# A change to a kernel

A Trainium2 kernel in raw Bass. Each change is traced through the code before it is run; then its result is given, and at the end why.

## The inputs

From the reference program:

~~~python
kernel_name = 'mk_vit_tower_d1_tok_img768_r4_a7be16'
~~~

The reference program's inputs, by name, type and shape:

~~~text
x: float32 [64, 3, 224, 224]
L0_tok_ln1_g: float32 [768]
L0_tok_ln1_b: float32 [768]
L0_tok_W: float32 [768, 192]
L0_tok_b: float32 [192]
L0_tok_ln2_g: float32 [192]
L0_tok_ln2_b: float32 [192]
L0_attn_w_qkv: float32 [576, 192]
L0_attn_b_qkv: float32 [576]
L0_attn_w_proj: float32 [192, 192]
L0_attn_b_proj: float32 [192]
L0_ffn_ln1_g: float32 [192]
L0_ffn_ln1_b: float32 [192]
L0_ffn_in_w: float32 [576, 192]
L0_ffn_in_b: float32 [576]
L0_ffn_out_w: float32 [192, 192]
L0_ffn_out_b: float32 [192]
L0_ffn_mlp_w1: float32 [192, 768]
L0_ffn_mlp_b1: float32 [768]
L0_ffn_mlp_w2: float32 [768, 192]
L0_ffn_mlp_b2: float32 [192]
L0_ffn_ln2_g: float32 [192]
L0_ffn_ln2_b: float32 [192]
L0_ffn_gate_w: float32 [4, 192]
L0_ffn_gate_b: float32 [4]
L0_ffn_exp_w1: float32 [4, 192, 768]
L0_ffn_exp_b1: float32 [4, 768]
L0_ffn_exp_w2: float32 [4, 768, 192]
L0_ffn_exp_b2: float32 [4, 192]
~~~

## The kernel

This version passes the check below. Parts that the changes do not touch are left out, as marked.

~~~python
import itertools
from contextlib import ExitStack
import concourse.bass as bass
from concourse import mybir
ALU = mybir.AluOpType
ACT = mybir.ActivationFunctionType
AX = mybir.AxisListType
F32 = mybir.dt.float32
F16 = mybir.dt.float16
EPS = 1e-5
WSCALE = 16.0
RSQRT_OPS = 2
COUNT_NAMES = itertools.count()
def wait(eng, sem, value):
    if not isinstance(value, int) or value > 0:
        eng.wait_ge(sem, value)
# ... lines 17 to 20 left out
def waits(eng, *counts):
    with ExitStack() as ctx:
        known = []
        for sem, value in counts:
            if not isinstance(value, int):
                reg = ctx.enter_context(eng.register(f"count{next(COUNT_NAMES)}"))
                eng.reg_mov(reg, value)
                value = reg
            known.append((sem, value))
        for sem, value in known:
            wait(eng, sem, value)
def attention_phase(nc, name, src, res, dst, w_qkv, b_qkv, w_proj, b_proj, head_major, affine, heads=12, spent=None):
    n_tok, dim = src.shape
# ... lines 34 to 36 left out
    NU = n_tok // unit_t
# ... lines 38 to 58 left out
    with ExitStack() as ctx:
        def sb(label, shape, dt):
            return ctx.enter_context(nc.sbuf_tensor(f"{name}_{label}", shape, dt))
        def ps(label, shape, dt=F32):
            return ctx.enter_context(nc.psum_tensor(f"{name}_{label}", shape, dt))
        def sem(label):
            return ctx.enter_context(nc.semaphore(f"{name}_{label}"))
# ... lines 66 to 79 left out
        gcol = sb("gcol", [128, 2], F32)
        bcol = sb("bcol", [128, 2], F32)
# ... lines 82 to 117 left out
        w_in = sem("w_in")
# ... lines 119 to 127 left out
        xn_s = sem("xn_s")
# ... lines 129 to 146 left out
        st_s = sem("st_s")
# ... lines 148 to 158 left out
        out_s = sem("out_s")
        OUTS, NORM, REC = 4, 5, 64
        LAG = {"W": 5, "X": 4, "L": 3, "P": 2, "M": 1, "C": 0, "O": -1, "Y": -2, "Z": -3}
        USES = {
# ... lines 163 to 166 left out
        def last_reader(use, step):
            order = [u for u in USES if BANK[u] == BANK[use]]
            for back in range(1, 4 * len(order)):
                at = order.index(use) - back
                _, kind, s, per_unit, this = USES[order[at % len(order)]]
# ... lines 172 to 175 left out
        def steps(eng, body):
            def kinds(s):
                return {k for k, lag in LAG.items() if 0 <= s + lag < NU}
            first, last = 5, NU - 6
            pairs_n = max(0, (last - first + 1) // 2)
            for s in range(-5, min(first, NU + 3)):
                body(s, s % 2, kinds(s))
            stop = first + 2 * pairs_n
            if pairs_n > 0:
                with eng.Fori(0, pairs_n) as i:
                    body(2 * i + first, first % 2, set(LAG))
                    body(2 * i + first + 1, (first + 1) % 2, set(LAG))
            for s in range(stop, NU + 3):
                body(s, s % 2, kinds(s))
# ... lines 190 to 199 left out
        def _(sp):
# ... lines 201 to 209 left out
            else:
                sp.dma_start(wraw[:, :, 0:dim], w_rows).then_inc(w_in, 16)
                sp.dma_start(wraw[:, :, dim:256], w_rows[:, :, 128:dim]).then_inc(w_in, 16)
                sp.dma_start(bq[:], b_qkv[0:4 * rows_q].rearrange("(m p) -> p m", p=rows_q),
                             allow_slow_non_contiguous=True).then_inc(w_in, 16)
# ... lines 215 to 229 left out
            def step(s, par, kinds):
# ... lines 231 to 241 left out
                if "O" in kinds:
                    u, b = s - 1, (par + 1) % 2
                    waits(sp,
# ... lines 245 to 247 left out
                if "L" in kinds and twice:
                    u = s + 3
                    wait(sp, xx_s, 4 * (u + 1))
                    sp.dma_start(r_rows[:, bass.ds(u * 4, 4), :], xx[:]).then_inc(res_s, 16)
                if "C" in kinds:
                    place_maxima(s, par, 1)
                if "W" in kinds:
                    u, b = s + 5, (par + 1) % 2
                    waits(sp,
                          (xn_s, NORM * (u - 1)),
                          (stat_s, 4 * (u - 1) + 1),
                          *(((xx_s, 4 * (u - 1)),) if twice else ()))
                    sp.dma_start(xin[b][:], g_rows[:, bass.ds(u * 4, 4), :]).then_inc(x_in, 16)
                if "P" in kinds:
                    load_stacks(s + 2, par, 0, 0)
                if "O" in kinds:
                    u = s - 1
                    waits(sp,
# ... lines 266 to 270 left out
                if "O" in kinds:
                    u = s - 1
                    waits(sp,
# ... lines 274 to 282 left out
                if "O" in kinds:
                    u, b = s - 1, (par + 1) % 2
                    waits(sp,
                          (xo_s, OUTS * (u - 1) + 1),
                          *(((res_s, 16 * (u + 1)),) if twice else ()))
                    sp.dma_start(xres[b][:], r_rows[:, bass.ds(u * 4, 4), :]).then_inc(xres_s, 16)
            def store_parts(u, b, which):
                waits(sp,
                      (ql_s, 4 * u + 2 * which + 2),
                      *((stk_s[which][a], 32 * (u - 1)) for a in range(2)))
                for slot, t in enumerate((qkh, qkl, qkh) if which else (qkh, qkh, qkl)):
                    sp.dma_start(qk_scr[b, which, slot].rearrange("(m p) t -> p m t", p=rows_q),
                                 t[:, 2 * which:2 * which + 2, :]).then_inc(scr_s[which], 16)
            def load_stacks(u, b, a, which):
                cols = slice(a * tok, (a + 1) * tok)
                waits(sp,
                      (st_s, SLOTS * (u - 2) + (a + 1) * pairs),
                      (scr_s[which], 48 * (u + 1)),
                      (stk_s[which][a], 32 * u))
                rows = qk_scr[b, which, :, :, cols].rearrange("s (d p j) t -> j (s d) p t", j=2, d=hd)
                for j in range(2):
                    dest = (kst if which else qst)[b][64 * j:64 * j + STACK, :, a, 0:tok]
                    sp.dma_start(dest, rows[j]).then_inc(stk_s[which][a], 16)
            def place_maxima(u, b, a):
                waits(sp,
# ... lines 308 to 312 left out
            steps(sp, step)
            sp.wait_ge(out_s, 16 * NU)
# ... lines 315 to 317 left out
        def _(pool):
# ... lines 319 to 330 left out
            def step(s, par, kinds):
                if "X" in kinds:
                    u = s + 4
                    at, var = SCALE_OPS * u, mv[:, :, 1]
                    scale, shift = scales[par], shifts[par]
                    wait(pool, mv_s, 4 * (u + 1))
                    pool.tensor_tensor(scale[:, 0, :], var, eps[:], ALU.add).then_inc(scale_s, 1)
                    pool.wait_ge(scale_s, at + 1)
                    n = 1
                    if twice:
                        pool.tensor_tensor(scale[:, 1, :], scale[:, 0, :], eps[:], ALU.mult).then_inc(scale_s, 1)
                        pool.wait_ge(scale_s, at + 2)
                        pool.tensor_tensor(scale[:, 1, :], scale[:, 1, :], var, ALU.add).then_inc(scale_s, 1)
                        pool.wait_ge(scale_s, at + 3)
                        n = 2
                    pool.tensor_tensor(scale[:, 0:n, :], scale[:, 0:n, :],
                                       minus_half[:, 0:4 * n].rearrange("p (n t) -> p n t", n=n), ALU.pow).then_inc(scale_s, 1)
                    pool.wait_ge(scale_s, at + SCALE_OPS - 2)
                    for i in range(n):
                        ins = pool.tensor_tensor(shift[:, i, :], scale[:, i, :], mv[:, :, 0], ALU.mult)
                    ins.then_inc(scale_s, 1)
                    pool.wait_ge(scale_s, at + SCALE_OPS - 1)
                    pool.tensor_tensor(shift[:, 0:n, :], shift[:, 0:n, :],
                                       minus_one[:, 0:4 * n].rearrange("p (n t) -> p n t", n=n), ALU.mult).then_inc(scale_s, 1)
                    wait(pool, xt_s, 2 * u)
                    if twice:
                        wait(pool, res_s, 16 * u)
                    pool.wait_ge(scale_s, at + SCALE_OPS)
                    pool.tensor_tensor(settled[:], eps[:], eps[:], ALU.add)
                    for t in range(4):
                        pool.tensor_scalar(xn[:, t, 0:dim], xin[par][:, t, :], scale[:, n - 1, t:t + 1], shift[:, n - 1, t:t + 1],
                                           ALU.mult, ALU.add).then_inc(xn_s, 1)
                    pool.wait_ge(xn_s, NORM * u + 4)
                    pool.tensor_tensor(xn[:, :, dim:256], xn[:, :, 128:dim],
                                       ones[0:half_t, 0:tail].unsqueeze(1).to_broadcast([half_t, 4, tail]), ALU.mult).then_inc(xn_s, 1)
                    if twice:
                        for t in range(4):
                            pool.tensor_scalar(xx[:, t, :], xin[par][:, t, :], scale[:, 0, t:t + 1], shift[:, 0, t:t + 1],
                                               ALU.mult, ALU.add).then_inc(xx_s, 1)
                if "O" in kinds:
                    u, b = s - 1, (par + 1) % 2
                    wait(pool, pr_s, OUTS * (u - 1))
                    wait(pool, rec_s, REC * (u + 1))
                    for g in range(3):
                        pool.tensor_tensor(cn[b][:, g, :], ctxs[b][:, g, :], rec[:, g, :], ALU.mult).then_inc(cn_s, 1)
            steps(pool, step)
# ... lines 377 to 379 left out
        def _(act):
            act.wait_ge(w_in, 16 * n_w_loads)
# ... lines 382 to 384 left out
            else:
                act.wait_ge(consts, 9)
                for part in range(2):
                    act.mul(bspread[:, part, :], ones[:], bcol[:, part:part + 1]).then_inc(w_f, 1)
# ... lines 389 to 394 left out
            if affine is not None:
                act.wait_ge(w_f, 6)
                for part in range(2):
                    act.mul(wg[:, part, :], wf[:, part, :], gcol[:, part:part + 1]).then_inc(w_f, 1)
            def step(s, par, kinds):
                for k in range(SLOTS):
                    if k in (0, 2) and "O" in kinds:
                        context(s - 1, (par + 1) % 2, 4 + k // 2)
                    if "L" in kinds:
                        u, b = s + 3, (par + 1) % 2
                        if k in (4, 6):
                            high_part(u, b, k // 2 - 2)
                        if k in (9, 11):
                            high_rows(u, (k - 9) // 2)
                    if k in (4, 6, 8, 10) and "C" in kinds:
                        context(s, par, k // 2 - 2)
                    if k in (5, 7) and "P" in kinds:
                        high_rows(s + 2, (k - 1) // 2)
                    if "C" in kinds:
                        wait(act, pv_s, GROUPS * s + (k - PT) // 2 + 1)
                        wait(act, st_s, SLOTS * s + k + 1)
                        act.activation(pt[k % PT][:].rearrange("p j a t -> p j (a t)"), st_ps[0:half_t, :, 0:unit_t],
                                       ACT.Exp, scale=sm_scale).then_inc(exp_s, 1)
                    if k == 2 and "C" in kinds:
                        maxima_row(s, 1)
                    if k == 8 and "M" in kinds:
                        maxima_row(s + 1, 0)
            def high_rows(u, m):
                wait(act, scr_s[m // 2], 48 * u)
                wait(act, qk_s, 4 * u + m + 1)
                act.activation(qkh[:, m, :], misc[BANK[f"QK{m}"]][0:rows_q, 0:unit_t], ACT.Identity,
# ... lines 426 to 439 left out
            steps(act, step)
        @block.vector
        def _(dve):
# ... lines 443 to 458 left out
            if affine is not None:
                dve.wait_ge(b_ps, 1)
                dve.scalar_tensor_tensor(out=bq16[:], in0=bq[:], scalar=WSCALE, in1=misc[0][0:rows_q, 0:4],
                                         op0=ALU.mult, op1=ALU.add).then_inc(w_ok, 1)
                dve.wait_ge(b_ps, 2)
                dve.scalar_tensor_tensor(out=bv16[:].rearrange("p h d -> p (h d)"), in0=bv[:], scalar=WSCALE,
                                         in1=misc[1][0:half_t, 0:dim], op0=ALU.mult, op1=ALU.add).then_inc(w_ok, 1)
            def step(s, par, kinds):
                for k in range(SLOTS):
                    if k == 0 and "C" in kinds:
                        maxima(s, SLOTS - 1)
                    if k > 0 and "M" in kinds:
                        maxima(s + 1, k - 1)
                    if k == 0 and "C" in kinds:
                        negated_maxima(s, 1)
                    if k == 6 and "M" in kinds:
                        negated_maxima(s + 1, 0)
                    if k == 6 and "O" in kinds:
                        u = s - 1
                        wait(dve, is_s, 16 * u)
                        wait(dve, sum_s, 16 * (u + 1))
                        dve.reciprocal(inv[:], sums[:]).then_inc(inv_s, 1)
                    if k in (1, 4) and "M" in kinds:
                        values(s + 1, (par + 1) % 2, k // 4)
                    if k in (5, 7) and "P" in kinds:
                        low_rows(s + 2, (k - 1) // 2)
                    if "L" in kinds:
                        if k in (9, 11):
                            low_rows(s + 3, (k - 9) // 2)
                        if k in (3, 5):
                            low_part(s + 3, (par + 1) % 2, (k - 3) // 2)
                    if k in (2, 7, 9, 11) and "Y" in kinds:
                        out_rows(s - 2, par, {2: 0, 7: 1, 9: 2, 11: 3}[k])
                    if k == 10 and "W" in kinds:
                        statistics(s + 5, (par + 1) % 2, 0)
                    if "X" in kinds:
                        u = s + 4
                        if k == 0:
                            statistics(u, par, 2)
                        if k == 2:
                            wait(dve, scale_s, SCALE_OPS * u)
                            wait(dve, stat_s, 4 * (u + 1))
                            dve.memset(spacer[:], 0.0)
                            for t in range(4):
                                dve.bn_aggr(mv[:, t, :], stats[:, t, :]).then_inc(mv_s, 1)
# ... lines 504 to 511 left out
            def negated_maxima(u, a):
                wait(dve, mx_s, SLOTS * u + pairs * (a + 1))
                wait(dve, mt_s, 2 * u + a - 1)
                dve.tensor_scalar(negm[:, a], mx[:, a], -1.0 / MROW, None, ALU.mult).then_inc(nm_s, 1)
            def statistics(u, b, first):
                if first == 0:
                    wait(dve, mv_s, 4 * u)
                    wait(dve, x_in, 16 * (u + 1))
                for t in (first, first + 1):
                    dve.bn_stats(stats[:, t, :], xin[b][:, t, :]).then_inc(stat_s, 1)
            def low_part(u, b, part):
# ... lines 523 to 527 left out
                else:
                    dve.scalar_tensor_tensor(out=xl[b][:, 1, 0:unit_t], in0=xh[b][:, 1, 0:unit_t], scalar=lo_mask[:, 0:1],
                                             in1=turned, op0=ALU.mult, op1=ALU.add).then_inc(xl_s, 1)
            def low_rows(u, m):
                wait(dve, scr_s[m // 2], 48 * u)
                wait(dve, qh_s, 4 * u + m + 1)
                dve.scalar_tensor_tensor(out=qkl[:, m, :], in0=misc[BANK[f"QK{m}"]][0:rows_q, 0:unit_t],
                                         scalar=bq16[:, m:m + 1], in1=qkh[:, m, :],
                                         op0=ALU.add, op1=ALU.subtract).then_inc(ql_s, 1)
            def values(u, b, n):
# ... lines 538 to 541 left out
                for x in range(2):
                    ins = dve.tensor_tensor(vp[b][:, 2 * n + x, :, 0:hd], v[:, x], bv16[:], ALU.add)
                ins.then_inc(vp_s, 1)
            def out_rows(u, b, x):
                if x == 0:
                    wait(dve, out_s, 16 * (u - 1))
                    wait(dve, xres_s, 16 * (u + 1))
                wait(dve, pr_s, OUTS * u + x + 1)
                dve.scalar_tensor_tensor(out=xo[b][:, x, :], in0=pr_ps[0:half_t, 0:dim], scalar=1.0 / WSCALE,
                                         in1=xres[b][:, x, :], op0=ALU.mult, op1=ALU.add).then_inc(xo_s, 1)
            steps(dve, step)
        @block.tensor
        def _(pe):
            pe.wait_ge(consts, 9)
            pe.wait_ge(w_in, 16 * n_w_loads)
# ... lines 557 to 571 left out
            if affine is not None:
                for m in range(4):
                    cs = slice(m * rows_q, (m + 1) * rows_q)
                    pe.matmul(misc[0][0:rows_q, m:m + 1], wf[:, 0, cs], bcol[:, 0:1], start=True, stop=False)
                    ins = pe.matmul(misc[0][0:rows_q, m:m + 1], wf[0:tail, 1, cs], bcol[0:tail, 1:2], start=False, stop=True)
# ... lines 577 to 581 left out
            def step(s, par, kinds):
                def take(use):
                    last = last_reader(use, s)
                    if last is not None:
                        wait(pe, *last)
                    return misc[BANK[use]]
                for k in range(SLOTS):
                    if k in (0, 2) and "O" in kinds:
                        weighted_sums(s - 1, (par + 1) % 2, 4 + k // 2)
                    if k in (4, 6, 8, 10) and "C" in kinds:
                        weighted_sums(s, par, k // 2 - 2, 2 * s + 2 if k == 4 else 2 * s + 3 if k == 10 and "M" in kinds else None)
                    if k in (1, 3) and "M" in kinds:
                        values(take(f"V{k // 2}"), s + 1, (par + 1) % 2, k // 2)
                    if k in (5, 7) and "P" in kinds:
                        rows(take(f"QK{k // 2}"), s + 2, par, k // 2)
                    if k in (9, 11) and "L" in kinds:
                        rows(take(f"QK{k // 2 - 4}"), s + 3, (par + 1) % 2, k // 2 - 4)
                    if "C" in kinds:
                        scores(s, par, k)
                    if k == 0 and "C" in kinds:
                        turned_scores(s, par, SLOTS - 1)
                    if k > 0 and "M" in kinds:
                        turned_scores(s + 1, (par + 1) % 2, k - 1)
                    if k in (3, 5) and "L" in kinds:
                        turn_rows(take(f"T{k // 2 - 1}"), s + 3, k // 2 - 1)
                    if "Y" in kinds:
                        for g in {1: (0,), 2: (1, 2), 4: (0, 1), 5: (2,), 8: (0, 1), 9: (2,), 10: (0, 1), 11: (2,)}.get(k, ()):
                            project(s - 2, par, (0, 0, 0, 0, 1, 1, 1, 1, 2, 2, 3, 3)[k], g)
                    if k == 2 and "C" in kinds:
                        turn_maxima(s, 1)
                    if k == 8 and "M" in kinds:
                        turn_maxima(s + 1, 0)
            def scores(u, b, k):
# ... lines 615 to 624 left out
                ins.then_inc(st_s, 1)
# ... lines 626 to 638 left out
            def weighted_sums(u, b, g6, row=None):
                a, first = g6 // 3, 4 * g6
# ... lines 641 to 646 left out
                for kt in range(2):
                    for h4 in range(4):
                        h = (first + h4) % heads
                        ins = pe.matmul(pv_ps[32 * h4:32 * h4 + 32, 0:tok], vp[b][:, 2 * a + kt, h, :], pt[(first + h4) // 2 % PT][:, h4 % 2, kt, :],
                                        start=(kt == 0), stop=(kt == 1), tile_position=(0, 32 * h4))
                ins.then_inc(pv_s, 1)
            def rows(bank, u, b, m):
# ... lines 654 to 667 left out
            def turn_rows(bank, u, part):
                if part == 0:
                    wait(pe, xn_s, NORM * u + 4)
                else:
                    wait(pe, xn_s, NORM * (u + 1))
# ... lines 673 to 691 left out
                                start=(g == 0), stop=(g == 2))
                if g == 2:
                    ins.then_inc(pr_s, 1)
            steps(pe, step)
def products(pe, out, terms):
    for i, (lhs, rhs) in enumerate(terms):
        ins = pe.matmul(out, lhs, rhs, start=(i == 0), stop=(i == len(terms) - 1))
    return ins
def tokenize_phase(nc, img, dst, ln1_g, ln1_b, w, bias, ln2_g, ln2_b):
# ... lines 701 to 709 stand in the diff
    UPG = cols // 2
    NU = n_groups * UPG
    half = feats // 2
    assert n_img % G_IMG == 0 and KT % 2 == 0
    with ExitStack() as ctx:
        def sb(label, shape, dt):
            return ctx.enter_context(nc.sbuf_tensor(f"t_{label}", shape, dt))
        def ps(label, shape, dt=F32):
            return ctx.enter_context(nc.psum_tensor(f"t_{label}", shape, dt))
        def sem(label):
            return ctx.enter_context(nc.semaphore(f"t_{label}"))
        ident = sb("ident", [128, 128], F32)
        ones = sb("ones", [128, R], F32)
        wraw = sb("wraw", [128, KT, dim], F32)
        wf = sb("wf", [128, KT, dim], F32)
        wh = sb("wh", [128, KT, dim], F16)
        wl = sb("wl", [128, KT, dim], F16)
        gcol = sb("gcol", [128, KT], F32)
        bcol = sb("bcol", [128, KT], F32)
        g16 = sb("g16", [128, KT], F32)
        bspread = sb("bspread", [128, KT, R], F32)
# ... lines 731 to 736 left out
        g2 = sb("g2", [R, dim], F32)
        b2 = sb("b2", [R, dim], F32)
        rows = [sb(f"rows{i}", [R, chans, line], F32) for i in range(2)]
# ... lines 740 to 744 left out
        minus_half = sb("minus_half", [R, 2], F32)
        xn = [sb(f"xn{i}", [R, feats], F32) for i in range(2)]
        xh = [[sb(f"xh{i}{t}", [128, KT, R], F16) for t in range(2)] for i in range(2)]
        xl = [[sb(f"xl{i}{t}", [128, KT, R], F16) for t in range(2)] for i in range(2)]
        stats2 = sb("stats2", [R, 2, 6], F32)
        mv2 = [sb(f"mv2_{i}", [R, 2, 2], F32) for i in range(2)]
        spacer = sb("spacer", [R, 1], F32)
        minus_one = sb("minus_one", [R, 2], F32)
# ... lines 753 to 759 stand in the diff
        rows_in = sem("rows_in")
# ... lines 761 to 788 stand in the diff
            w_view = w.rearrange("(q c) e -> c q e", c=chans)
            per = feats // chans // 128
# ... lines 791 to 825 stand in the diff
            pool.memset(ones[:], 1.0).then_inc(consts, 1)
            pool.memset(eps[:], EPS).then_inc(consts, 1)
            pool.memset(minus_half[:], -0.5).then_inc(consts, 1)
            pool.memset(minus_one[:], -1.0).then_inc(consts, 1)
            pool.memset(eps2[:], EPS * WSCALE * WSCALE).then_inc(consts, 1)
            pool.memset(first_two[:], 0.0).then_inc(consts, 1)
            pool.memset(row_mask[:], 0.0).then_inc(consts, 1)
            pool.wait_ge(consts, 8)
            pool.memset(first_two[0:2, :], 1.0).then_inc(consts, 1)
            pool.wait_ge(consts, 9)
            pool.affine_select(out=row_mask[:], in_=row_mask[:], compare_op=ALU.not_equal, fill=-1.0, base=-1,
# ... lines 837 to 845 stand in the diff
                    wait(pool, rsqrt_s, RSQRT_OPS * (u + 1))
# ... lines 847 to 860 stand in the diff
                    wait(pool, rsqrt2_s, RSQRT_OPS * (u + 1))
# ... lines 862 to 881 stand in the diff
                        act.activation(xn[t][:].rearrange("r (a x) -> r a x", x=patch), patches(rows[gb], 2 * v + t), ACT.Identity,
                                       scale=rstd[b][:, t:t + 1], bias=shift[b][:, t:t + 1]).then_inc(xn_s, 1)
                    for t in range(2):
                        wait(act, tr_s, 2 * u + t + 1)
# ... lines 886 to 899 stand in the diff
            dve.tensor_copy(wh[:], wf[:]).then_inc(w_ok, 1)
            dve.wait_ge(w_ok, 2 + 2 * KT)
            dve.tensor_tensor(wl[:], wf[:], wh[:], ALU.subtract).then_inc(w_ok, 1)
            dve.wait_ge(bp_s, 1)
            dve.tensor_tensor(brow[:], yp[0][0:R, 0:dim], bias_row[:], ALU.add).then_inc(bp_s, 1)
            dve.wait_ge(bp_s, 2)
            dve.tensor_scalar(brow[:], brow[:], WSCALE, None, ALU.mult).then_inc(bp_s, 1)
            dve.wait_ge(bp_s, 3)
            dve.tensor_copy(brow_hi[:], brow[:]).then_inc(bp_s, 1)
            dve.wait_ge(bp_s, 4)
# ... lines 910 to 941 stand in the diff
                        dve.bn_stats(stats2[:, t, :], yp[b][0:R, t * dim:(t + 1) * dim]).then_inc(st2_s, 1)
                    wait(dve, st2_s, 2 * (u + 1))
# ... lines 944 to 950 stand in the diff
            for k in range(KT):
                ins = pe.matmul(yp[0][0:R, 0:dim], bspread[:, k, :], wraw[:, k, :], start=(k == 0), stop=(k == KT - 1))
            ins.then_inc(bp_s, 1)
# ... lines 954 to 960 stand in the diff
                        wait(pe, xn_s, 2 * u + t + 1)
                        wait(pe, xl_s, 2 * (u - 1) + t + 1)
                        for k in range(KT):
                            a, kk = divmod(k, KT // 2)
# ... lines 965 to 971 stand in the diff
                            wait(pe, yn_s, 2 * (u - 1))
                        ins = products(pe, yp[b][0:R, t * dim:(t + 1) * dim],
# ... lines 974 to 980 stand in the diff
    n_exp = experts[0].shape[0]
    NF = n_exp + 1
    P = 128
    T = 2 * P
    NU = n_tok // T
    CH = hid // P
    tail = dim - P
    MLP = n_exp
# ... lines 989 to 991 left out
    NT = 2 * NU + SPARE
# ... lines 993 to 1001 left out
    batch_of = [b for b in range(NB) for _ in range(sizes[b])]
# ... lines 1003 to 1009 left out
    with ExitStack() as ctx:
        def sb(label, shape, dt):
            return ctx.enter_context(nc.sbuf_tensor(f"f_{label}", shape, dt))
        def sem(label):
            return ctx.enter_context(nc.semaphore(f"f_{label}"))
# ... lines 1015 to 1018 left out
        before = sb("before", [P, P], F16)
# ... lines 1020 to 1031 left out
        gb = sb("gb", [P, n_exp], F32)
        below = sb("below", [P, n_exp, n_exp], F32)
        above = sb("above", [P, n_exp, n_exp], F32)
        gcol = sb("gcol", [P, 2], F32)
        bcol = sb("bcol", [P, 2], F32)
# ... lines 1037 to 1101 left out
        bank = [ctx.enter_context(nc.psum_tensor(f"f_bank{i}", [P, 512], F32)) for i in range(8)]
# ... lines 1103 to 1105 left out
        w_in = [sem(f"w_in{i}") for i in range(2)]
# ... lines 1107 to 1123 left out
        out_s = sem("out_s")
        st_s = sem("st_s")
        mv_s = sem("mv_s")
        rsqrt_s = sem("rsqrt_s")
        xn_s = sem("xn_s")
# ... lines 1129 to 1172 left out
        def _(sp):
            def load_weights(n):
# ... lines 1175 to 1177 left out
                sp.dma_start(w1f[n % 2][:, 0, :], w1s[f][0:P]).then_inc(w_in[n % 2], 16)
                for part in range(2):
                    sp.dma_start(w1f[n % 2][part * tail:(part + 1) * tail, 1, :], w1s[f][P:dim]).then_inc(w_in[n % 2], 16)
                sp.dma_start(w2f[n % 2][:], w2s[f].rearrange("(c p) e -> p c e", p=P)).then_inc(w_in[n % 2], 16)
# ... lines 1182 to 1191 left out
            for f in range(NF):
                sp.dma_start(b1c[:, f, :], b1s[f].rearrange("(c p) -> p c", p=P), allow_slow_non_contiguous=True).then_inc(small_in, 16)
                sp.dma_start(b2f[0:2, f, :], b2s[f].partition_broadcast(2)).then_inc(small_in, 16)
            sp.dma_start(graw[:], gate_w).then_inc(small_in, 16)
            sp.dma_start(gb[:], gate_b.partition_broadcast(P)).then_inc(small_in, 16)
            for col, vec in ((gcol, ln_g), (bcol, ln_b)):
                v = vec.rearrange("(p o) -> p o", o=1)
                sp.dma_start(col[:, 0:1], v[0:P]).then_inc(small_in, 16)
                for part in range(2):
                    sp.dma_start(col[part * tail:(part + 1) * tail, 1:2], v[P:dim]).then_inc(small_in, 16)
# ... lines 1202 to 1207 left out
            def store(u):
                wait(sp, acc_s, u + 1)
                wait(sp, out_s, 16 * u)
                sp.dma_start(o_rows[:, 2 * u:2 * u + 2, :], acc[u % 3][:]).then_inc(out_s, 16)
# ... lines 1212 to 1220 left out
            for e in range(n_exp):
                at = sp.value_load(pad_at[0:1, e:e + 1], min_val=0, max_val=n_exp * CAP - T)
                sp.dma_start(listed[bass.ds(at, T), :].rearrange("(t p) d -> p t d", p=P), padrows[:, e]).then_inc(pad_s, 16)
# ... lines 1224 to 1228 left out
            for i in range(NT):
# ... lines 1230 to 1232 left out
                sp.dma_start(xg[i % 3][:], listed[bass.ds(at, T), :].rearrange("(t p) d -> p t d", p=P)).then_inc(xg_s[i % 3], 16)
# ... lines 1234 to 1236 left out
        def _(pool):
# ... lines 1238 to 1271 left out
            def scatter(u):
                b = batch_of[u]
                wait(pool, idx_s, b + 1)
                for t in range(2):
                    for c in range(2):
                        j = 2 * t + c
                        wait(pool, sc_s[j], 16 * u)
                        pool.indirect_dma_start(listed, bass.IndirectOffsetOnAxis(ap=idx[b % 2][:, 2 * (u - first_unit[b]) + t, c:c + 1], axis=0),
                                                xr[:, 2 * (u % RING) + t, :], None).then_inc(sc_s[j], 16)
            done = 0
            for s in range(NU + 6):
                if 2 <= s < NU + 2:
# ... lines 1284 to 1286 left out
                    wait(pool, out_s, 16 * (u - 2))
                    pool.tensor_tensor(acc[u % 3][:], x4[u % 3][:], hres[u % 4][:], ALU.add).then_inc(acc_s, 1)
                    wait(pool, mv_s, 2 * (u + 1))
                    wait(pool, xn_s, XN * u)
# ... lines 1291 to 1297 left out
            pool.wait_ge(out_s, 16 * NU)
            for i in range(NT):
# ... lines 1300 to 1303 left out
                for t in range(2):
                    pool.indirect_dma_start(out, bass.IndirectOffsetOnAxis(ap=idg[i % 3][:, t:t + 1], axis=0), yo[i % 3][:, t, :], None,
                                            compute_op=ALU.add).then_inc(add_s[t], 16)
        @block.scalar
        def _(act):
# ... lines 1309 to 1313 left out
            def high_parts(n):
                f = LAYERS[n]
                act.wait_ge(w_in[n % 2], 16 * W_DMAS * (n // 2 + 1))
# ... lines 1317 to 1322 left out
            def hidden(u, pair):
# ... lines 1324 to 1328 left out
                for c in (2 * pair, 2 * pair + 1):
                    src = p1[q % 2][:, (c % 2) * T:(c % 2) * T + T]
                    act.activation(hh[u % 2][:, c, :], src, ACT.Gelu, bias=b1c[:, MLP, c:c + 1], scale=1.0 / WSCALE).then_inc(hh_s, 1)
                    act.activation(hf[pair][:, c % 2, :], src, ACT.Gelu, bias=b1c[:, MLP, c:c + 1], scale=1.0 / WSCALE).then_inc(hf_s, 1)
            def affine_tokens(u):
                wait(act, tm_s, u + 1)
                wait(act, pg_s, u)
                for part in range(2):
                    act.activation(xf[:, part, :], tm[:, part * T:(part + 1) * T], ACT.Identity,
                                   scale=gcol[:, part:part + 1], bias=bcol[:, part:part + 1]).then_inc(xf_s, 1)
# ... lines 1339 to 1359 left out
            def affine_rows(i):
                wait(act, tg_s, i + 1)
                wait(act, el_s, 2 * i)
                for part in range(2):
                    act.activation(xf[:, part, :], tg[i % 2][:, part * T:(part + 1) * T], ACT.Identity,
                                   scale=gcol[:, part:part + 1], bias=bcol[:, part:part + 1]).then_inc(ef_s, 1)
            def expert_hidden(i, pair, e):
# ... lines 1367 to 1369 left out
                for c in (2 * pair, 2 * pair + 1):
                    act.activation(hf[pair][:, c % 2, :], p1[q % 2][:, (c % 2) * T:(c % 2) * T + T], ACT.Gelu,
                                   bias=b1c[:, bass.ds(e, 1), c], scale=1.0 / WSCALE).then_inc(ehf_s, 1)
# ... lines 1373 to 1384 left out
        def _(dve):
# ... lines 1386 to 1392 left out
            dve.scalar_tensor_tensor(out=b2r[:], in0=b2h[:], scalar=row_mask[:, 0:1], in1=b2f[:],
                                     op0=ALU.mult, op1=ALU.add).then_inc(g_f, 1)
            dve.tensor_copy(id_col[:], ids[:, 0:4]).then_inc(g_f, 1)
            def low_parts(n):
                f = LAYERS[n]
                for j, (wf, wh, wl) in enumerate(((w1f[n % 2], w1h, w1l), (w2f[n % 2], w2h, w2l))):
                    dve.wait_ge(w_hi, 2 * n + j + 1)
                    dve.scalar_tensor_tensor(out=wl[:, f], in0=wf[:], scalar=WSCALE, in1=wh[:, f],
                                             op0=ALU.mult, op1=ALU.subtract).then_inc(w_lo, 1)
            def low_tokens(u):
# ... lines 1403 to 1405 left out
                dve.scalar_tensor_tensor(out=ml[u % 2][:, 1, :], in0=mh[u % 2][:, 1, :], scalar=lo_mask[:, 0:1], in1=tx[:, T:2 * T],
                                         op0=ALU.mult, op1=ALU.add).then_inc(ml_s, 1)
# ... lines 1408 to 1414 left out
            def residual(u):
                wait(dve, p2_s, 2 * (u + 1))
                wait(dve, acc_s, u - 2)
                wait(dve, xn_s, XN * (u - 2))
                wait(dve, x_in[u % 4], 48 * (u // 4 + 1))
                dve.scalar_tensor_tensor(out=x4[u % 3][:], in0=p2[u % 2][:, 0:2 * dim].rearrange("p (t d) -> p t d", t=2),
                                         scalar=1.0 / WSCALE, in1=xin[u % 4][:, :, 0:dim],
                                         op0=ALU.mult, op1=ALU.add).then_inc(x4_s, 1)
                dve.wait_ge(x4_s, u + 1)
                for t in range(2):
                    dve.bn_stats(stats[:, t, :], x4[u % 3][:, t, :]).then_inc(st_s, 1)
                wait(dve, rsqrt_s, RSQRT_OPS * u)
                dve.wait_ge(st_s, 2 * (u + 1))
# ... lines 1428 to 1430 left out
            def normed(u):
# ... lines 1432 to 1435 left out
                for t in range(2):
                    dve.tensor_scalar(xr[:, at + t, 0:dim], x4[u % 3][:, t, :], mv[:, t, 0:1], rstd[:, t:t + 1],
                                      ALU.subtract, ALU.mult).then_inc(xn_s, 1)
# ... lines 1439 to 1446 left out
            def choose(b):
                m, at = 2 * sizes[b], PRE * b
                four = [P, m, n_exp, n_exp]
                rows = lg[:, 0:m].unsqueeze(3).to_broadcast(four)
                cols = lg[:, 0:m].unsqueeze(2).to_broadcast(four)
# ... lines 1452 to 1545 left out
            steps = [P, n_exp, NT]
# ... lines 1547 to 1628 left out
        def _(pe):
# ... lines 1630 to 1654 left out
            def second_product(u, c):
                t, first = c // 3, 2 * (c % 3)
# ... lines 1657 to 1742 left out
            def expert_second(i, c, e):
                t, first = c // 3, 2 * (c % 3)
# ... lines 1745 to 1774 left out
    n_tok, dim = out.shape[0] * out.shape[1], out.shape[2]
    def scratch(label):
        return nc.dram_tensor(label, (n_tok, dim), F32, kind="Internal").ap()
# ... lines 1778 to 1810 left out
~~~

## The check

Each version is built for the chip and then run in the instruction-level simulator with its race detector on. The run must end, and the outputs must be finite and agree with the reference within bounds. A version can fail by a data race, a semaphore race, a deadlock, NaN or inf, wrong values, a read of memory that it has not written, or a refusal by the build. The simulator fills memory that was never written with NaN and refuses most reads of bytes that still belong to an earlier tile.

## Change 1, to the kernel above

~~~diff
--- before.py
+++ after.py
@@ -701,9 +701,13 @@
     n_img, chans, side, _ = img.shape
     patch = 16
     cols = side // patch
-    G_IMG = 8
-    R = G_IMG * cols
-    n_groups = n_img // G_IMG
+    G_IMG = 16
+    G_ROWS = cols // 2
+    R = G_IMG * G_ROWS
+    n_groups = 2 * n_img // G_IMG
+    PARTS = 4
+    N_LOADS = chans * PARTS
+    YN = 4
     feats, dim = w.shape
     KT = feats // 128
     line = patch * side
@@ -753,7 +757,7 @@
         rstd2 = [sb(f"rstd2_{i}", [R, 2], F32) for i in range(2)]
         shift2 = [sb(f"shift2_{i}", [R, 2], F32) for i in range(2)]
         eps2 = sb("eps2", [R, 2], F32)
-        yn = [sb(f"yn{i}", [R, 2, dim], F32) for i in range(2)]
+        yn = [sb(f"yn{i}", [R, 2, dim], F32) for i in range(YN)]
         turned = [ps(f"turned{i}", [128, 2, 512]) for i in range(2)]
         yp = [ps(f"yp{i}", [128, 512]) for i in range(2)]
         consts, w_in, w_ok, bp_s = sem("consts"), sem("w_in"), sem("w_ok"), sem("bp_s")
@@ -761,28 +765,21 @@
         st_s, mv_s, rsqrt_s, sh_s = sem("st_s"), sem("mv_s"), sem("rsqrt_s"), sem("sh_s")
         xn_s, tr_s, xh_s, xl_s = sem("xn_s"), sem("tr_s"), sem("xh_s"), sem("xl_s")
         yp_s, sh2_s, st2_s, mv2_s, rsqrt2_s, yn_s = (sem("yp_s"), sem("sh2_s"), sem("st2_s"), sem("mv2_s"), sem("rsqrt2_s"), sem("yn_s"))
-        aff, out_s = sem("aff"), sem("out_s")
+        aff, out_s = sem("aff"), [sem(f"out_s{i}") for i in range(YN)]
         LAG = {"A": 2, "B": 1, "C": 0, "D": -1}
-        BODY = 2 * UPG
-        def steps(eng, body):
-            def kinds(s):
-                return {k for k, lag in LAG.items() if 0 <= s + lag < NU}
-            first = 3
-            n = (NU - 2 - first) // BODY
-            for s in range(-2, first):
-                body(s, s, 0, kinds(s))
-            if n > 0:
-                with eng.Fori(0, n) as i:
-                    for c in range(first, first + BODY):
-                        body(BODY * i + c, c, i, set(LAG))
-            for s in range(first + BODY * max(n, 0), NU + 1):
-                body(s, s, 0, kinds(s))
-        def group(c, i, lag):
-            g, v = divmod(c + lag, UPG)
-            return 2 * i + g, g % 2, v
+        def steps(body):
+            for s in range(-2, NU + 1):
+                body(s, {k for k, lag in LAG.items() if 0 <= s + lag < NU})
         def patches(buf, col):
             return buf[:].rearrange("r c (l x) -> r (c l) x", l=patch)[:, :, col * patch:(col + 1) * patch]
-        out_rows = dst.rearrange("(r x) d -> r x d", x=cols)
+        out_rows = dst.rearrange("(i h x) d -> i h x d", h=cols, x=cols)
+        lines = patch // PARTS
+        def load(eng, g, which):
+            c, part = divmod(which, PARTS)
+            src = img[g // 2 * G_IMG:(g // 2 + 1) * G_IMG, c].rearrange("i (h l) x -> i h l x", l=patch)
+            src = src[:, g % 2 * G_ROWS:(g % 2 + 1) * G_ROWS, part * lines:(part + 1) * lines].rearrange("i h l x -> i h (l x)")
+            to = rows[g % 2][:, c, part * lines * side:(part + 1) * lines * side].rearrange("(i h) y -> i h y", i=G_IMG)
+            eng.dma_start(to, src).then_inc(rows_in, 16)
         block = ctx.enter_context(nc.Block())
         @block.sync
         def _(sp):
@@ -791,35 +788,32 @@
             for k in range(KT):
                 c, q = divmod(k, per)
                 sp.dma_start(wraw[:, k, :], w_view[c, q * 128:(q + 1) * 128, :]).then_inc(w_in, 16)
-                for col, vec in ((gcol, ln1_g), (bcol, ln1_b)):
-                    v = vec.rearrange("(q c) -> c q", c=chans)[c, q * 128:(q + 1) * 128].rearrange("(p o) -> p o", o=1)
-                    sp.dma_start(col[:, k:k + 1], v, allow_slow_non_contiguous=True).then_inc(w_in, 16)
+            for col, vec in ((gcol, ln1_g), (bcol, ln1_b)):
+                for c in range(chans):
+                    v = vec.rearrange("(q p c) -> c p q", c=chans, p=128)[c]
+                    sp.dma_start(col[:, c * per:(c + 1) * per], v, allow_slow_non_contiguous=True).then_inc(w_in, 16)
             for t, vec in ((bias_row, bias), (g2, ln2_g), (b2, ln2_b)):
                 sp.dma_start(t[:], vec.partition_broadcast(R)).then_inc(w_in, 16)
-            def load(g, b, images):
-                for j in images:
-                    src = img[bass.ds(g * G_IMG + j, 1)].rearrange("o c (h l) x -> (o h) c (l x)", l=patch)
-                    sp.dma_start(rows[b][j * cols:(j + 1) * cols], src).then_inc(rows_in, 16)
-            def step(s, c, i, kinds):
+            def step(s, kinds):
+                if "D" in kinds:
+                    u = s - 1
+                    g, v = divmod(u, UPG)
+                    wait(sp, aff, 2 * (u + 1))
+                    to = out_rows[g // 2 * G_IMG:(g // 2 + 1) * G_IMG, g % 2 * G_ROWS:(g % 2 + 1) * G_ROWS, 2 * v:2 * v + 2]
+                    sp.dma_start(to.rearrange("i h x d -> i h (x d)"),
+                                 yn[u % YN][:].rearrange("(i h) x d -> i h (x d)", i=G_IMG)).then_inc(out_s[u % YN], 16)
                 if "B" in kinds:
-                    g, gb, v = group(c, i, 1)
-                    if v < G_IMG // 2 and not (isinstance(g, int) and g + 1 >= n_groups):
+                    u = s + 1
+                    g, v = divmod(u, UPG)
+                    if v < 4 and g + 1 < n_groups:
                         if v == 0:
-                            waits(sp,
-                                  (xn_s, 2 * (s + 1)),
-                                  (st_s, 4 * (s + 1) + 1))
-                        else:
-                            wait(sp, xn_s, 2 * (s + 1))
-                        load(g + 1, 1 - gb, (2 * v, 2 * v + 1))
-                if "D" in kinds:
-                    g, gb, v = group(c, i, -1)
-                    waits(sp,
-                          (aff, 2 * (s - 1) + 2),
-                          (out_s, 16 * (s - 1)))
-                    sp.dma_start(out_rows[bass.ds(g * R, R), 2 * v:2 * v + 2, :], yn[(c - 1) % 2][:]).then_inc(out_s, 16)
-            load(0, 0, range(G_IMG))
-            steps(sp, step)
-            sp.wait_ge(out_s, 16 * NU)
+                            wait(sp, xn_s, 2 * u)
+                            wait(sp, st_s, 4 * u)
+                        for which in range(v * N_LOADS // 4, (v + 1) * N_LOADS // 4):
+                            load(sp, g + 1, which)
+            steps(step)
+            for i in range(YN):
+                sp.wait_ge(out_s[i], 16 * ((NU - i + YN - 1) // YN))
         @block.gpsimd
         def _(pool):
             pool.memset(ident[:], 0.0).then_inc(consts, 1)
@@ -837,9 +831,9 @@
                                pattern=[[0, 1]], channel_multiplier=1).then_inc(consts, 1)
             pool.affine_select(out=ident[:], in_=ident[:], compare_op=ALU.not_equal, fill=1.0, base=0,
                                pattern=[[-1, 128]], channel_multiplier=1).then_inc(consts, 1)
-            def step(s, c, i, kinds):
+            def step(s, kinds):
                 if "A" in kinds:
-                    u, b = s + 2, c % 2
+                    u, b = s + 2, s % 2
                     wait(pool, mv_s, 2 * (u + 1))
                     wait(pool, xn_s, 2 * (u - 1))
                     rsqrt(pool, rsqrt_s, u * RSQRT_OPS, mv[b][:, :, 1], rstd[b][:], eps[:], minus_half[:])
@@ -847,14 +841,8 @@
                     pool.tensor_tensor(shift[b][:], mv[b][:, :, 0], rstd[b][:], ALU.mult).then_inc(sh_s, 1)
                     wait(pool, sh_s, 2 * u + 1)
                     pool.tensor_tensor(shift[b][:], shift[b][:], minus_one[:], ALU.mult).then_inc(sh_s, 1)
-                if "D" in kinds:
-                    u, b = s - 1, (c - 1) % 2
-                    wait(pool, yn_s, 2 * (u + 1))
-                    pool.tensor_tensor(yn[b][:], yn[b][:], g2[:].unsqueeze(1).to_broadcast([R, 2, dim]), ALU.mult).then_inc(aff, 1)
-                    wait(pool, aff, 2 * u + 1)
-                    pool.tensor_tensor(yn[b][:], yn[b][:], b2[:].unsqueeze(1).to_broadcast([R, 2, dim]), ALU.add).then_inc(aff, 1)
                 if "C" in kinds:
-                    u, b = s, c % 2
+                    u, b = s, s % 2
                     wait(pool, mv2_s, 2 * (u + 1))
                     wait(pool, yn_s, 2 * (u - 1))
                     rsqrt(pool, rsqrt2_s, u * RSQRT_OPS, mv2[b][:, :, 1], rstd2[b][:], eps2[:], minus_half[:])
@@ -862,20 +850,29 @@
                     pool.tensor_tensor(shift2[b][:], mv2[b][:, :, 0], rstd2[b][:], ALU.mult).then_inc(sh2_s, 1)
                     wait(pool, sh2_s, 2 * u + 1)
                     pool.tensor_tensor(shift2[b][:], shift2[b][:], minus_one[:], ALU.mult).then_inc(sh2_s, 1)
-            steps(pool, step)
+                if "D" in kinds:
+                    u, b = s - 1, (s - 1) % YN
+                    wait(pool, yn_s, 2 * (u + 1))
+                    pool.tensor_tensor(yn[b][:], yn[b][:], g2[:].unsqueeze(1).to_broadcast([R, 2, dim]), ALU.mult).then_inc(aff, 1)
+                    wait(pool, aff, 2 * u + 1)
+                    pool.tensor_tensor(yn[b][:], yn[b][:], b2[:].unsqueeze(1).to_broadcast([R, 2, dim]), ALU.add).then_inc(aff, 1)
+            steps(step)
         @block.scalar
         def _(act):
-            act.wait_ge(w_in, 16 * (3 * KT + 3))
+            for which in range(N_LOADS):
+                load(act, 0, which)
+            act.wait_ge(w_in, 16 * (KT + 2 * chans + 3))
             act.mul(g16[:], gcol[:], WSCALE).then_inc(w_ok, 1)
             act.wait_ge(w_ok, 1)
             act.wait_ge(consts, 2)
             for k in range(KT):
                 act.mul(wf[:, k, :], wraw[:, k, :], g16[:, k:k + 1]).then_inc(w_ok, 1)
                 act.mul(bspread[:, k, :], ones[:], bcol[:, k:k + 1]).then_inc(w_ok, 1)
-            def step(s, c, i, kinds):
+            def step(s, kinds):
                 if "B" in kinds:
-                    u, b = s + 1, (c + 1) % 2
-                    _, gb, v = group(c, i, 1)
+                    u, b = s + 1, (s + 1) % 2
+                    g, v = divmod(u, UPG)
+                    gb = g % 2
                     for t in range(2):
                         wait(act, sh_s, 2 * (u + 1))
                         wait(act, tr_s, 2 * (u - 1) + t + 1)
@@ -886,14 +883,14 @@
                         wait(act, yp_s, u - 1)
                         act.copy(xh[b][t][:].rearrange("p (a k) r -> p a (k r)", a=2), turned[t][:, :, 0:KT // 2 * R]).then_inc(xh_s, 1)
                 if "D" in kinds:
-                    normalise(s - 1, (c - 1) % 2)
+                    normalise(s - 1, (s - 1) % 2)
             def normalise(u, b):
                 wait(act, sh2_s, 2 * (u + 1))
-                wait(act, out_s, 16 * (u - 1))
+                wait(act, out_s[u % YN], 16 * (u // YN))
                 for t in range(2):
-                    act.activation(yn[b][:, t, :], yp[b][0:R, t * dim:(t + 1) * dim], ACT.Identity,
+                    act.activation(yn[u % YN][:, t, :], yp[b][0:R, t * dim:(t + 1) * dim], ACT.Identity,
                                    scale=rstd2[b][:, t:t + 1], bias=shift2[b][:, t:t + 1]).then_inc(yn_s, 1)
-            steps(act, step)
+            steps(step)
         @block.vector
         def _(dve):
             dve.wait_ge(w_ok, 1 + 2 * KT)
@@ -910,32 +907,33 @@
             dve.wait_ge(consts, 11)
             dve.scalar_tensor_tensor(out=brow_parts[:], in0=brow_hi[:], scalar=row_mask[:, 0:1], in1=brow[:],
                                      op0=ALU.mult, op1=ALU.add).then_inc(bp_s, 1)
-            def step(s, c, i, kinds):
+            def step(s, kinds):
                 if "A" in kinds:
-                    u, b = s + 2, c % 2
-                    g, gb, v = group(c, i, 2)
-                    wait(dve, rows_in, 16 * G_IMG * (g + 1))
+                    u, b = s + 2, s % 2
+                    g, v = divmod(u, UPG)
+                    gb = g % 2
+                    wait(dve, rows_in, 16 * N_LOADS * (g + 1))
                     wait(dve, mv_s, 2 * u)
                     for t in range(2):
                         for h in range(2):
                             x = patches(rows[gb], 2 * v + t)[:, h * (half // patch):(h + 1) * (half // patch), :]
                             dve.bn_stats(stats[:, t, h, :], x).then_inc(st_s, 1)
                 if "A" in kinds:
-                    u, b = s + 2, c % 2
+                    u, b = s + 2, s % 2
                     wait(dve, sh_s, 2 * (u - 1))
                     wait(dve, st_s, 4 * (u + 1))
                     dve.memset(spacer[:], 0.0)
                     for t in range(2):
                         dve.bn_aggr(mv[b][:, t, :], stats[:, t]).then_inc(mv_s, 1)
                 if "B" in kinds:
-                    u, b = s + 1, (c + 1) % 2
+                    u, b = s + 1, (s + 1) % 2
                     for t in range(2):
                         wait(dve, xh_s, 2 * u + t + 1)
                         wait(dve, yp_s, u - 1)
                         dve.tensor_tensor(xl[b][t][:].rearrange("p (a k) r -> p a (k r)", a=2), turned[t][:, :, 0:KT // 2 * R],
                                           xh[b][t][:].rearrange("p (a k) r -> p a (k r)", a=2), ALU.subtract).then_inc(xl_s, 1)
                 if "C" in kinds:
-                    u, b = s, c % 2
+                    u, b = s, s % 2
                     wait(dve, yp_s, u + 1)
                     wait(dve, mv2_s, 2 * u)
                     for t in range(2):
@@ -944,7 +942,7 @@
                     dve.memset(spacer[:], 0.0)
                     for t in range(2):
                         dve.bn_aggr(mv2[b][:, t, :], stats2[:, t, :]).then_inc(mv2_s, 1)
-            steps(dve, step)
+            steps(step)
         @block.tensor
         def _(pe):
             pe.wait_ge(w_ok, 1 + 2 * KT)
@@ -954,7 +952,7 @@
             pe.wait_ge(bp_s, 5)
             pe.wait_ge(consts, 11)
             pe.wait_ge(w_ok, 3 + 2 * KT)
-            def step(s, c, i, kinds):
+            def step(s, kinds):
                 if "B" in kinds:
                     u = s + 1
                     for t in range(2):
@@ -965,7 +963,7 @@
                             ins = pe.transpose(turned[t][:, a, kk * R:(kk + 1) * R], xn[t][:, k * 128:(k + 1) * 128], ident[0:R, 0:R])
                         ins.then_inc(tr_s, 1)
                 if "C" in kinds:
-                    u, b = s, c % 2
+                    u, b = s, s % 2
                     for t in range(2):
                         wait(pe, xl_s, 2 * u + t + 1)
                         if t == 0:
@@ -974,7 +972,7 @@
                                        [(x[b][t][:, k, :], m[:, k, :]) for k in range(KT) for x, m in ((xh, wh), (xh, wl), (xl, wh))]
                                        + [(first_two[:], brow_parts[:])])
                     ins.then_inc(yp_s, 1)
-            steps(pe, step)
+            steps(step)
 def ffn_phase(nc, x3, h1, out, mlp, experts, ln_g, ln_b, gate_w, gate_b):
     n_tok, dim = x3.shape
     hid = mlp[0].shape[1]
~~~

### Trace

1. Hunks in order.
 - Sizes: `G_IMG` 8 to 16, `G_ROWS = cols // 2`, `R = G_IMG * G_ROWS`, `n_groups = 2 * n_img // G_IMG`; new `PARTS = 4`, `N_LOADS`, `YN = 4`.
 - `yn` goes from 2 to 4 buffers.
 - `out_s` becomes a list of four semaphores. The `Fori` loop is gone and `steps` is fully unrolled. `out_rows` is reshaped. A new `load(eng, g, which)` fills `rows[g % 2]` and increments `rows_in`.
 - SP: column loads for `gcol`/`bcol` are batched; the output store comes before the row loads; new waits guard the loads; the final waits cover `out_s[i]`.
 - Pool: block "D" moves behind "C", on `yn[(s-1) % YN]`.
 - ACT: issues the 12 loads of group 0; new `w_in` count; `normalise` uses `u % YN`.
 - DVE: waits `rows_in` at `16 * N_LOADS * (g + 1)`. PE: the signature, the index `b` and the `steps` call change.

2. Sizes. Before, R = 8 * cols; now 16 * (cols // 2), equal for even `cols`. The group count `n_img / 8` is unchanged if `n_img` is a multiple of 16, which the assert demands. With chans = 3, `N_LOADS` = 12, one group raises `rows_in` by 192. Each PSUM and SBUF row shape keyed on R is unchanged, so `turned` and `yp` keep their banks.

3. `yn` and `out_s`. Can ACT overwrite a buffer that is still being stored? For u = 0..3, `wait(act, out_s[u % YN], 16 * (u // YN))` has value 0, on fresh buffers. For u = 4 it is `out_s[0] >= 16`, the store of unit 0. For u = 5 it is `out_s[1] >= 16`. The store of unit 4 is issued after `aff >= 10`, which follows the normalise that waited for store 0, so two stores never share one semaphore in flight. The final count with NU = 56: slot 0 has units 0, 4, ..., 52, and (56 - 0 + 3) // 4 = 14; slot 2 has 2, 6, ..., 54, and (56 - 2 + 3) // 4 = 14. These agree.

4. Pool order. Does "C" before "D" form a cycle? At s = 1, "C" waits `mv2_s >= 4` and `yn_s >= 0`; "D" waits `yn_s >= 2`. DVE's unit 1 statistics need `yp_s >= 2`; PE's unit 1 waits `yn_s` at 0. ACT's normalise of unit 0 needs `sh2_s >= 2`, from Pool at s = 0. At s = 2, Pool "C" wants `yn_s >= 2`, which ACT gives at its own s = 1 and which needs no Pool "D". PE's unit 2 wants `yn_s >= 2` for `yp[0]`, also met. The order has no cycle.

5. Small vectors. `"(q p c) -> c p q"` at c gives element (q * 128 + p) * chans + c, the same as the old `(q c)` view sliced at q * 128. The destination is columns c * per .. c * per + per, and k = c * per + q. Counts: KT weights + 2 * chans columns + 3 broadcasts matches `16 * (KT + 2 * chans + 3)`. Parity: `s % 2` for s = -2, -1 gives 0, 1, as units 0 and 1 need.

6. Space and instruction stream. Two extra `yn` buffers of 2 * dim * 4 bytes are a small growth.

7. The SBUF side of `load`: `rearrange("(i h) y -> i h y", i=G_IMG)` gives dim 0 a step of G_ROWS partitions and dim 1 a step of one partition. The Trainium skill's DMA rules say that such a pattern, with a later dim stepping whole partitions, builds and runs but mis-addresses on the chip, because the partition comes from dim 0 only. The store from `yn` has the same shape. Whether the simulator follows that reading or the flat one is not shown. This remains a second risk.

8. `rows_in`. Who increments it before DVE's first read? ACT issues 12 loads of group 0 at its start, with no wait. SP reaches s = -1: "B" has u = 0, g = 0, v = 0. The guards are `wait(sp, xn_s, 2 * u)` and `wait(sp, st_s, 4 * u)`, both 0, and `wait` emits nothing for a value of 0. SP then issues loads 0..2 of group 1. At s = 0, u = 1, v = 1: "D" is not in kinds (s - 1 = -1), there is no guard, and loads 3..5 of group 1 go out. Only at s = 1 does SP stop, on `aff >= 2`.

9. So six group 1 loads, worth 96, may be in flight beside the twelve of group 0, worth 192. DVE at unit 0 waits `rows_in >= 192`. Is there an order between the two sets? SP issues its weight loads first, but issuing them waits for nothing, and before these group 1 loads no SP wait names `rows_in`, `st_s >= 1` or anything of ACT. The Trainium skill says completion is not FIFO even for one issuing engine, and that two DMAs in flight on one semaphore can fill each other's count. Six group 0 loads plus six group 1 loads meet 192, with half of `rows[0]` absent.

10. What did the removed code do here? The old guard was `(st_s, 4 * (s + 1) + 1)`, which at s = -1 is `st_s >= 1`. The first `bn_stats` comes after DVE's `rows_in` wait, so that value proved all of group 0 had been counted before SP added more. The new `4 * u` drops exactly that +1.

11. A later group: g = 1, u = UPG. The guard is now `st_s >= 4 * UPG`, meaning group 0's statistics are complete. This protects the buffer being overwritten, `rows[0]`, and `xn_s >= 2 * UPG` covers ACT's reads. It does not prove `rows_in >= 384` was passed, since the DVE wait for unit UPG lies after those increments. Group 2 loads still cannot mix with unfinished group 1 loads, because SP's `aff >= 12` wait ahead of them at s = 6 follows Pool's `mv_s` wait for unit 8, which DVE meets only after its `rows_in >= 384` wait. The fault does not repeat at the later boundaries.

12. Weighing. The semaphore fault lies at the first `rows_in` wait: increments from SP and ACT are unordered, and different sets can meet 192. The stale read of `rows[0]` is its data-side consequence. The partition-split pattern is less certain in simulation. No deadlock or space refusal appeared. The expected report is a semaphore race on `rows_in` at DVE's wait for group 0.

Verdict before the run: it fails with a semaphore race (chance of passing: 8 in 100).

### Result

The version was refused by the build.

~~~text
AssertionError: Cannot rearrange SBTensorHandle or PSumTensorHandle across different partitions
  line 814, in _: steps(step)
  line 772, in steps: body(s, {k for k, lag in LAG.items() if 0 <= s + lag < NU})
  line 813, in step: load(sp, g + 1, which)
  line 781, in load: to = rows[g % 2][:, c, part * lines * side:(part + 1) * lines * side].rearrange("(i h) y -> i h y", i=G_IMG)
~~~

## Trying a fix

Step 7 found this split: the assertion stops line 781, `.rearrange("(i h) y -> i h y", i=G_IMG)` on `rows`, called from line 813. The repair here takes whole partition slices there and in the `yn` store, and partitions become row-major. Step 10's dropped `+1` returns too.

~~~diff
--- before.py
+++ after.py
@@ -706,6 +706,5 @@
     R = G_IMG * G_ROWS
     n_groups = 2 * n_img // G_IMG
-    PARTS = 4
-    N_LOADS = chans * PARTS
+    N_LOADS = G_ROWS
     YN = 4
     feats, dim = w.shape
@@ -774,11 +773,8 @@
             return buf[:].rearrange("r c (l x) -> r (c l) x", l=patch)[:, :, col * patch:(col + 1) * patch]
         out_rows = dst.rearrange("(i h x) d -> i h x d", h=cols, x=cols)
-        lines = patch // PARTS
         def load(eng, g, which):
-            c, part = divmod(which, PARTS)
-            src = img[g // 2 * G_IMG:(g // 2 + 1) * G_IMG, c].rearrange("i (h l) x -> i h l x", l=patch)
-            src = src[:, g % 2 * G_ROWS:(g % 2 + 1) * G_ROWS, part * lines:(part + 1) * lines].rearrange("i h l x -> i h (l x)")
-            to = rows[g % 2][:, c, part * lines * side:(part + 1) * lines * side].rearrange("(i h) y -> i h y", i=G_IMG)
-            eng.dma_start(to, src).then_inc(rows_in, 16)
+            row = g % 2 * G_ROWS + which
+            src = img[g // 2 * G_IMG:(g // 2 + 1) * G_IMG, :, row * patch:(row + 1) * patch, :].rearrange("i c l x -> i c (l x)")
+            eng.dma_start(rows[g % 2][which * G_IMG:(which + 1) * G_IMG, :, :], src).then_inc(rows_in, 16)
         block = ctx.enter_context(nc.Block())
         @block.sync
@@ -800,7 +796,7 @@
                     g, v = divmod(u, UPG)
                     wait(sp, aff, 2 * (u + 1))
-                    to = out_rows[g // 2 * G_IMG:(g // 2 + 1) * G_IMG, g % 2 * G_ROWS:(g % 2 + 1) * G_ROWS, 2 * v:2 * v + 2]
-                    sp.dma_start(to.rearrange("i h x d -> i h (x d)"),
-                                 yn[u % YN][:].rearrange("(i h) x d -> i h (x d)", i=G_IMG)).then_inc(out_s[u % YN], 16)
+                    for h in range(G_ROWS):
+                        to = out_rows[g // 2 * G_IMG:(g // 2 + 1) * G_IMG, g % 2 * G_ROWS + h, 2 * v:2 * v + 2, :]
+                        sp.dma_start(to, yn[u % YN][h * G_IMG:(h + 1) * G_IMG, :, :]).then_inc(out_s[u % YN], 16)
                 if "B" in kinds:
                     u = s + 1
@@ -809,10 +805,10 @@
                         if v == 0:
                             wait(sp, xn_s, 2 * u)
-                            wait(sp, st_s, 4 * u)
+                            wait(sp, st_s, 4 * u + 1)
                         for which in range(v * N_LOADS // 4, (v + 1) * N_LOADS // 4):
                             load(sp, g + 1, which)
             steps(step)
             for i in range(YN):
-                sp.wait_ge(out_s[i], 16 * ((NU - i + YN - 1) // YN))
+                sp.wait_ge(out_s[i], 16 * G_ROWS * ((NU - i + YN - 1) // YN))
         @block.gpsimd
         def _(pool):
@@ -887,5 +883,5 @@
             def normalise(u, b):
                 wait(act, sh2_s, 2 * (u + 1))
-                wait(act, out_s[u % YN], 16 * (u // YN))
+                wait(act, out_s[u % YN], 16 * G_ROWS * (u // YN))
                 for t in range(2):
                     act.activation(yn[u % YN][:, t, :], yp[b][0:R, t * dim:(t + 1) * dim], ACT.Identity,
~~~

Every transfer now has one partition dim of `G_IMG` on both sides, and load and store share the order `h * G_IMG + i`, which nothing between them reads. `out_s` counts grow by `G_ROWS` in both waits. `st_s >= 4 * u + 1` puts each group's increments after the DVE wait for the group before. Remaining risks are the shared `rows_in` of two queues and an unseen limit on the larger number of stores; both look smaller than the cured faults. Chance of passing: 84 in 100.

The patched version passed the check.

The run confirms that whole partition slices in `load` and in the `yn` store build, and that the patched version passes; it was not run on a chip. The patch cures the fault. It gives up the split into `PARTS` and the single store per unit, now `G_ROWS` stores. The `+1` delays group 1's loads behind the first `bn_stats`, and no run tested it alone. "Every transfer" holds for rows and outputs only: the column loads still use 128 partitions.

## Why change 1 failed

The message gives the rule: a `rearrange` of an `SBTensorHandle` or `PSumTensorHandle` may not cross partitions, so the call fails while the SP body is traced, before any timing counts. Its likely ground is what the Trainium skill's DMA page says of such a pattern, that the partition is taken from dim 0 only. Before the change the row loads sliced whole partitions, `rows[b][j * cols:(j + 1) * cols]`, and the store took `yn[(c - 1) % 2][:]` unsplit.

On a chip. The build refuses this version, so no program exists and nothing reaches a chip.

The trace in hindsight. Step 7 quoted the right expression and the right rule for the chip, but relied on "builds and runs" and called the pattern "a second risk". It took the skill's account of a DMA pattern as proof that this `rearrange` call is legal. A build refusal should have been ranked first, since it precedes any run.

Step 12 ruled out only a deadlock and a space refusal, and ranked the split by how the simulator would read it. Steps 8 to 11 argue for a semaphore race on `rows_in` that this version never reached (not run). The patched version restores the guard of step 10, so each later group's increments follow the DVE wait for the group before; its pass does not show what the race detector would have said without that guard. Step 6 gave the size of a `yn` buffer but no total against the space in a partition, which did not matter here.

To carry over. When an SBUF or PSUM tensor of a raw Bass kernel (an `SBTensorHandle` or `PSumTensorHandle`) gains a `rearrange`, in a DMA or elsewhere, check whether it splits the first (partition) dimension; this builder refuses that before any timing question arises. In a DMA, do the split on the DRAM side instead, or slice whole ranges of partitions.
